# A change to a kernel

A Trainium2 kernel in Tile. Each change is traced through the code before it is run; then its result is given, and at the end why.

## The inputs

The reference program's inputs, by name, type and shape:

~~~text
x: float32 [4, 256, 256]
fside_BxSxS_0: float32 [4, 256, 256]
cond_512: float32 [4, 64]
L0_cond_w: float32 [256]
L0_cond_u: float32 [256]
L0_attn_w_qkv: float32 [256, 8192]
L0_attn_w_z: float32 [256, 4096]
L0_attn_w_b: float32 [256, 32]
L0_attn_w_a: float32 [256, 32]
L0_attn_conv_w: float32 [8192, 4]
L0_attn_dt_bias: float32 [32]
L0_attn_a_log: float32 [32]
L0_attn_norm_w: float32 [128]
L0_attn_w_out: float32 [4096, 256]
L0_cond2_w: float32 [256]
L0_cond2_u: float32 [256]
L0_ffn_gate_w: float32 [64, 256]
L0_ffn_gate_bias: float32 [64]
L0_ffn_w1: float32 [64, 64, 256]
L0_ffn_w2: float32 [64, 256, 64]
L0_ffn_shared_up: float32 [256, 256]
L0_ffn_shared_down: float32 [256, 256]
L1_cond_w: float32 [256]
L1_cond_u: float32 [256]
L1_attn_W_in: float32 [1024, 256]
L1_attn_conv_w: float32 [512, 512]
L1_attn_W_x: float32 [160, 512]
L1_attn_W_dt: float32 [512, 128]
L1_attn_b_dt: float32 [512]
L1_attn_D: float32 [512]
L1_attn_W_out: float32 [256, 512]
L1_cond2_w: float32 [256]
L1_cond2_u: float32 [256]
L1_ffn_w_router: float32 [256, 8]
L1_ffn_w_fc: float32 [8, 256, 256]
L1_ffn_w_proj: float32 [8, 256, 256]
~~~

## The kernel

This version passes the check below. Parts that the changes do not touch are left out, as marked.

~~~python
import itertools
from contextlib import ExitStack
import numpy as np
import concourse.bass as bass
import concourse.tile as tile
from concourse import mybir
from concourse._compat import with_exitstack
F32 = mybir.dt.float32
F32R = mybir.dt.float32r
BF16 = mybir.dt.bfloat16
AF = mybir.ActivationFunctionType
ALU = mybir.AluOpType
AX = mybir.AxisListType
PSUM = bass.MemoryType.PSUM
DRAM = bass.MemoryType.DRAM
P = 128
B, T, C = 4, 256, 256
NTOK = B * T
NH = 16
BIG = 3.0e38
IDENT, LT, SL, MASK = range(4)
GROUP, HALVES = 2, 2
UNITS = GROUP * HALVES
PENDING = 9
VO, ACC, VN, TWICE = 2, 2, 1, ("wkq",)
OO, RE, ST, ZS = 2, 1, 1, 1
BANKS = {"keys": 1, "prepare": 2, "values": 1, "complete": 1, "finish": 2, "output": 1}
AHEAD = 7
# ... lines 29 to 35 stand in the diff
NEXT_TAGS = {"vo0", "vo1", "back_attn0", "back_attn1", "back_kq", "back_k_tok"}
EARLY_BANKS = {"prepare", "values", "complete"}
URGENT = None
def _constants():
    r = np.arange(P)[:, None]
    c = np.arange(P)[None, :]
    m = np.zeros((P, 4, P), np.float32)
    m[:, IDENT] = r == c
    m[:, LT] = r <= c
    m[:, SL] = r > c
    m[:, MASK] = np.where(r > c, -1.0e30, 0.0)
    return m
def _indicators():
    m = np.zeros((32, 4, P), np.float32)
    for p in range(4):
        m[3 + 3 * p : 6 + 3 * p, p] = -1.0
    return m.reshape(32, 4 * P)
def _lower8():
# ... lines 54 to 61 left out
def _lay_out(i):
# ... lines 63 to 69 left out
    wu = [i[f"{n}_{v}"] for n in ("L0_cond", "L0_cond2", "L1_cond", "L1_cond2") for v in "wu"]
    d["wu"] = np.ascontiguousarray(np.stack(wu).reshape(4, 2, 2, P).transpose(3, 0, 1, 2))
    qkv = _rows(i["L0_attn_w_qkv"])
    kq = [qkv[:, :, at : at + 2048].reshape(P, 2, NH, P) for at in (2048, 0)]
    d["wkq"] = np.ascontiguousarray(np.concatenate(kq, 3).transpose(2, 0, 1, 3))
    wv = qkv[:, :, 4096:].reshape(P, 2, NH, 256)
    d["wv"] = np.ascontiguousarray(wv.transpose(2, 0, 1, 3))
    wz = _rows(i["L0_attn_w_z"]).reshape(P, 2, NH, 256)
    d["wz"] = np.ascontiguousarray(wz.transpose(2, 0, 1, 3))
    wo = i["L0_attn_w_out"].reshape(NH, 2, P, C)
# ... lines 80 to 93 left out
    d["mixT"] = _rows(i["L1_attn_conv_w"].T)
    d["dskip"] = np.ascontiguousarray(i["L1_attn_D"].reshape(4, P).T)
    d["woutT"] = _rows(i["L1_attn_W_out"].T)
    d["router"] = _rows(i["L1_ffn_w_router"])
    fc = i["L1_ffn_w_fc"].reshape(8, 2, P, C)
    pj = i["L1_ffn_w_proj"].reshape(8, 2, P, C)
    fp = np.stack([fc, pj], 1)
    d["fcpj"] = np.ascontiguousarray(fp.transpose(0, 3, 1, 2, 4))
    return d
def _over(ap, axis, n):
    ap = ap.unsqueeze(axis)
    shape = list(ap.shape)
    shape[axis] = n
    return ap.to_broadcast(shape)
class Unit:
    def __init__(self, group, h, s, at, w):
        self.group, self.h, self.s, self.w, self.loads = group, h, s, w, s == 0
        self.tag = f"{h}_{s}"
# ... lines 112 to 128 stand in the diff
        nc = self.nc
        keep = self.keep = ctx.enter_context(tc.tile_pool(name="keep", bufs=1))
        self.xT = keep.tile([P, 2, NTOK], F32, name="sb_xT", tag="xT")
        self.act = [
            keep.tile([P, 2, NTOK], F32R, name=f"act{n}", tag=f"act{n}") for n in ("hi", "lo")
        ]
        self.neghalf = keep.tile([P, 4], F32, name="neghalf", tag="neghalf")
        nc.vector.memset(self.neghalf, -0.5)
        self.dram = ctx.enter_context(tc.tile_pool(name="dram", bufs=1, space=DRAM))
        self.rpool = ctx.enter_context(tc.tile_pool(name="rpool", bufs=2))
        self.scr = ctx.enter_context(tc.tile_pool(name="scr", bufs=1))
        self.ratios = [
            self.dram.tile([P, 2, NTOK], F32, name=f"ratio{c}", tag=f"ratio{c}") for c in range(4)
        ]
    def load(self, *names):
        for name in names:
            to = self.keep.tile(list(self.t[name].shape), F32, name=f"sb_{name}", tag=name)
            self.nc.sync.dma_start(out=to, in_=self.t[name])
            setattr(self, name, to)
    def split(self, x, hi, lo, first, second):
        if first is self.nc.scalar:
            first.copy(hi, x)
        else:
            first.tensor_scalar(hi, x, 1.0, 0.0, ALU.mult, ALU.add)
        second.tensor_tensor(lo, x, hi.bitcast(F32), ALU.subtract)
    def product(self, ps, pairs, start=True, stop=True):
        n = len(pairs)
        for k, ((ah, al), (bh, bl)) in enumerate(pairs):
            mm = self.nc.tensor.matmul
            mm(ps, ah, bh, start=start and k == 0, stop=False)
            mm(ps, ah, bl, start=False, stop=False)
            mm(ps, al, bh, start=False, stop=stop and k == n - 1)
    def const(self, at):
        return self.ident if at == IDENT else self.consts[:, at, :]
    def cond_scalars(self):
# ... lines 164 to 166 left out
        nc.scalar.activation(tf, tf, AF.Exp, scale=-1.0)
# ... lines 168 to 176 left out
        nc.scalar.activation(ew, self.wu[:, :, 0, :], AF.Exp)
        nc.scalar.activation(ew, ew, AF.Exp, scale=-1.0)
# ... lines 179 to 194 left out
    def ratio_piece(self, c, cc, b):
        nc = self.nc
        cols = slice(b * T, b * T + T)
        def new(n, shape=(P, 2, T)):
            return self.scr.tile(list(shape), F32, name=f"{n}_{c}_{cc}_{b}", tag=n)
        f = self.rpool.tile([P, T], F32, name=f"f_{c}_{cc}_{b}", tag="f")
# ... lines 201 to 204 left out
        X = E
        if c == 1:
            nc.sync.dma_start(out=X[:, 0], in_=self.euk[cc][:, cols])
        else:
            u = self.wu[:, c, 1, cc : cc + 1]
            nc.vector.tensor_scalar(X[:, 0], f, u, 30.0, ALU.add, ALU.min)
            nc.scalar.activation(X[:, 0], X[:, 0], AF.Exp)
# ... lines 212 to 222 left out
    def first_act(self):
# ... lines 224 to 226 left out
        halves = [slice(s * 512, s * 512 + 512) for s in range(2)]
        self.act0 = [[scratch(f"vo{cc}", f"act{cc}{s}", [P, 512], VO) for cc in range(2)] for s in range(2)]
        def load_f(name, cc, s):
            f = scratch("back_kq", name, [P, 512], 2)
            nc.sync.dma_start(out=f, in_=self.t["fT"][:, cc, halves[s]])
            return f
        def exp_u(c, cc, f, x):
            nc.vector.tensor_scalar(x, f, self.wu[:, c, 1, cc : cc + 1], 30.0, ALU.add, ALU.min)
            return nc.scalar.activation(x, x, AF.Exp).ins
# ... lines 236 to 238 left out
        nc.sync.dma_start(out=self.xT[:, :, halves[0]], in_=self.t["xT"][:, :, halves[0]])
        self.cond_scalars()
        for s in range(2):
            if s:
                nc.sync.dma_start(out=self.xT[:, :, halves[1]], in_=self.t["xT"][:, :, halves[1]])
                f = {(cc, 1): load_f(f"f{cc}1", cc, 1) for cc in range(2)}
            Es, num = [], []
            for cc in range(2):
                E = scratch("o", f"E{cc}{s}", [P, 2, 512], OO)
                nc.vector.tensor_scalar_min(E[:, 0], f[cc, s], 30.0)
                nc.scalar.activation(E[:, 0], E[:, 0], AF.Exp)
                nc.gpsimd.tensor_tensor(E[:, 1], E[:, 0], f[cc, s], ALU.mult)
                nc.sync.dma_start(out=self.ek[cc][:, :, halves[s]], in_=E)
                Es.append(E)
            Xs = [scratch("R", f"X{cc}{s}", [P, 2, 512], PENDING) for cc in range(2)]
            for cc, X in enumerate(Xs):
                last = exp_u(0, cc, f[cc, s], X[:, 0])
                nc.gpsimd.tensor_tensor(X[:, 1], X[:, 0], f[cc, s], ALU.mult)
            den, r, w = (scratch("R", f"{n}{s}", [P, 1024], PENDING) for n in ("den", "r", "w"))
            for cc, (E, X) in enumerate(zip(Es, Xs)):
# ... lines 259 to 264 left out
                num.append(F[:, 1])
            sig = [scratch(f"back_attn{cc}", f"sig{cc}{s}", [P, 512], 2) for cc in range(2)]
            with self.tc.issue_after(last):
                for cc in range(2):
                    nc.scalar.activation(sig[cc], self.xT[:, cc, halves[s]], AF.Sigmoid)
# ... lines 270 to 272 left out
            nc.scalar.activation(r, r, AF.Exp, scale=-1.0)
            nc.vector.tensor_tensor(den, den, r, ALU.mult)
            nc.vector.scalar_tensor_tensor(w, den, 2.0, r, ALU.subtract, ALU.mult)
            for cc in range(2):
# ... lines 277 to 287 left out
                self.split(act, *(a[:, cc, halves[s]] for a in self.act), nc.scalar, nc.vector)
            yield
        for s in range(2):
            for cc in range(2):
# ... lines 292 to 294 left out
                nc.sync.dma_start(out=self.euk[cc][:, halves[s]], in_=x)
        yield
    def conditioned(self, c, s, new):
# ... lines 298 to 300 left out
        for cc in range(2):
# ... lines 302 to 306 left out
            self.split(to, *(a[:, cc, cols] for a in self.act), nc.scalar, nc.vector)
            full.append(to)
        return full
    def gates(self):
# ... lines 311 to 317 left out
        nc.scalar.activation(na, self.dta[:, 1, :], AF.Exp)
# ... lines 319 to 321 left out
        for s in range(2):
            bank = scratch("finish", f"gates{s}", [P, 512])
            for t in range(4):
                for k in range(2):
                    nc.tensor.matmul(
                        bank[:, t * 64 : t * 64 + 64],
# ... lines 328 to 332 left out
            got = bank[:, :256].rearrange("p (b n w h) -> p n w h b", b=2, n=2, w=2)
            y = scratch("state", f"y{s}", [P, 2, 32, 2], ST)
            beta = scratch("rest", f"beta{s}", [P, 2, 32, 2], RE)
            for n in range(2):
                nc.scalar.activation(beta[:, n], got[:, n, 0], AF.Exp, scale=-1.0)
# ... lines 338 to 344 left out
            tmp = scratch("zs", f"softplus{s}", [P, 4, P], ZS)
            e, w, d, z = (tmp[:, k, :] for k in range(4))
            nc.vector.scalar_tensor_tensor(e, y, -1.0, y, ALU.mult, ALU.min)
            nc.scalar.activation(e, e, AF.Exp)
# ... lines 349 to 364 left out
            bank = scratch("finish", f"rows{s}", [P, 512])
            rows, fromstart, toend = (bank[:, k * P : k * P + P] for k in range(3))
# ... lines 367 to 377 left out
            nc.scalar.activation(flat(self.eG[:, s]), fromstart, AF.Exp)
            nc.scalar.activation(flat(self.decE[:, s]), toend, AF.Exp)
            yield
    def decay_operands(self):
# ... lines 382 to 389 left out
        indic = self.scratch("acc", "indic", [32, 512], ACC)
        nc.sync.dma_start(out=indic, in_=self.t["indic"])
        self.ones = keep.tile([P, 1], F32, name="ones", tag="ones")
        nc.gpsimd.memset(self.ones, 1.0)
        for n in range(4):
# ... lines 395 to 397 left out
            nc.scalar.copy(self.gr[n][:32, :], indic)
        for n in range(2):
            nc.gpsimd.memset(self.T64[n][:64], 0.0)
    def attention(self, between):
        nc, tc = self.nc, self.tc
        with ExitStack() as es:
            def pool(name, **kw):
                return es.enter_context(tc.tile_pool(name=name, bufs=1, reuse_waits="tile", **kw))
            self.early = pool("early", side="right")
            self.next = pool("next", side="right")
            self.ap = pool("ap")
            self.early_banks = pool("psum0", space=PSUM)
            self.banks = pool("psum1", space=PSUM)
            def load(name, to):
                nc.sync.dma_start(out=to, in_=self.t[name])
                return to
            first, gates = self.first_act(), self.gates()
            next(first)
            self.load("convw", "normw")
            self.consts = load("consts", self.scratch("vn", "consts", [P, 4, P], VN))
            self.wba = load("wba", self.scratch("wba", "wba", [P, 2, 64], 1))
            self.dta = load("dta", self.scratch("dta", "dta", [P, 2, 32], 1))
            self.ident = self.keep.tile([P, P], F32, name="ident", tag="ident")
# ... lines 421 to 429 stand in the diff
                    {
                        name: self.dram.tile(list(shape), F32, name=f"{name}_{h}_{x}", tag=f"{name}_{h}_{x}")
                        for name, shape in KEPT_SHAPES.items()
                    }
                    for h in range(NH)
                ]
                for x in range(HALVES)
            ]
            def together(*streams):
                streams = list(streams)
                while streams:
                    streams = [x for x in streams if next(x, self) is not self]
            def prepared(n):
# ... lines 443 to 455 stand in the diff
                    streams.append(self.output(units[n - 2]))
                if 0 < n <= len(units):
                    streams.append(self.finish(units[n - 1]))
# ... lines 459 to 471 stand in the diff
                together(*streams)
                if between.get(n):
                    with tc.issue_after(self.latest):
                        for f in between[n]:
                            f()
            together(self.route.half(1))
    def pool_of(self, tag):
        if tag in BANKS:
            return self.early_banks if tag in EARLY_BANKS else self.banks
        return self.early if tag in EARLY_TAGS else self.next if tag in NEXT_TAGS else self.ap
    def scratch(self, tag, name, shape, bufs=None, dtype=F32):
        bufs = bufs or BANKS[tag]
        return self.pool_of(tag).tile(shape, dtype, name=f"{name}_first", tag=tag, bufs=bufs)
    def tile(self, u, shape, name, bufs=1, dtype=F32, tag=None):
        tag = tag or name
        return self.pool_of(tag).tile(shape, dtype, name=f"{name}_{u.tag}", tag=tag, bufs=bufs)
    def bank(self, u, use, shape=(P, 512)):
        return self.pool_of(use).tile(list(shape), F32, name=f"{use}_{u.tag}", tag=use, bufs=BANKS[use])
    def weights(self, u, *names):
        nc = self.nc
        if not u.loads:
            return
        for name in names:
            tag, bufs = ("rawz", 1) if name == "wz" else ("raw", 2)
            raw = self.tile(u, [P, 2, 256], f"raw{name}", bufs=bufs, tag=tag)
            nc.sync.dma_start(out=raw, in_=self.t[name][u.h])
# ... lines 498 to 501 left out
            self.split(raw, *u.w[name], nc.gpsimd, nc.gpsimd)
    def convolved(self, u, use, wT, at, ci):
        nc = self.nc
        ps = self.bank(u, use)
        self.linear(ps, wT, at, self.act, u.cols)
        psv = ps.rearrange("p (b t) -> p b t", b=2)
        acc = self.tile(u, [P, 2, T], "acc", ACC)
        nc.scalar.activation(acc, psv, AF.Copy, scale=self.convw[:, ci, 3:4])
        for d in (1, 2, 3):
            nc.vector.scalar_tensor_tensor(
                acc[:, :, d:],
                psv[:, :, : T - d],
                self.convw[:, ci, 3 - d : 4 - d],
                acc[:, :, d:],
# ... lines 516 to 518 left out
        return acc
    def square(self, u, x, total):
        sq = self.tile(u, [P, P], "sqo", 2)
        self.nc.scalar.activation(sq, x, AF.Square, accum_out=total)
    def decays(self, units):
        nc = self.nc
        for u in units:
            u.decays = []
            for n in range(2):
                at = 2 * u.s + n
                gl, gr = self.gl[at], self.gr[at]
                rows = self.G[u.s, n * 64 + 4 * u.h : n * 64 + 4 * u.h + 4]
                nc.sync.dma_start(out=gl[3:15, :], in_=rows.rearrange("p k t -> (p k) t"))
                nc.sync.dma_start(
                    out=gr[:3, :].rearrange("k (p t) -> k p t", p=4),
                    in_=rows.rearrange("p k t -> k p t"),
                )
                ps = self.bank(u, "prepare", (P, 4, P))
                nc.tensor.matmul(ps, self.identb, _over(self.maskb, 1, 4), start=True, stop=False)
                flat = ps.rearrange("p q d -> p (q d)")
                nc.tensor.matmul(flat, gl, gr, start=False, stop=True)
                u.decays.append(self.tile(u, [P, 4, P], f"attn{n}", KEPT))
                nc.scalar.activation(u.decays[n], ps, AF.Exp)
        yield
    def lead(self, u, keys, prepare):
        yield from self.keys(u, keys)
        yield from self.prepare(u, prepare)
    def keys(self, u, use="keys"):
        nc, h = self.nc, u.h
        self.weights(u, "wkq")
        u.kq = [self.tile(u, [P, 2, 2, P], f"kq{n}", KQ) for n in range(2)]
        for j, first in enumerate((NH, 0)):
            acc = self.convolved(u, use, u.w["wkq"], j, first + h)
            for n in range(2):
                nc.scalar.activation(u.kq[n][:, :, j, :], acc[:, :, n * P : n * P + P], AF.Silu)
            yield
        nc.sync.dma_start(out=self.kept[u.s][h]["kq"], in_=u.kq[1])
    def prepare(self, u, use="prepare"):
        nc, h, s = self.nc, u.h, u.s
        ident = self.const(IDENT)
        heads = slice(2 * h, 2 * h + 2)
        def new(*args, **kw):
# ... lines 561 to 566 stand in the diff
        for b in range(2):
            nc.tensor.transpose(sums[:, b * P : b * P + P], kq[0][:, b, 0, :], ident)
        nc.scalar.copy(k_tok, sums[:, : 2 * P].rearrange("p (b d) -> p b d", b=2))
        nc.sync.dma_start(out=self.kept[s][h]["k_tok"], in_=k_tok)
        ss = sums[:, 2 * P : 2 * P + 8].rearrange("p (n b j) -> p n b j", n=2, b=2)
        for n in range(2):
            sq = new([P, 2, 2, P], "sq")
            nc.scalar.activation(sq, kq[n], AF.Square)
            for b in range(2):
                for j in range(2):
                    nc.tensor.matmul(
                        ss[:, n, b, j : j + 1], sq[:, b, j, :], self.ones, start=True, stop=True
                    )
        yield
        k2, n1, n2 = (new([P, 2, 2], name, 2) for name in ("k2", "n1", "n2"))
        nc.vector.tensor_scalar_add(k2, ss[:, :, :, 0], 1e-6)
        q2 = new([P, 2, 2], "q2", 2)
        nc.vector.tensor_scalar(q2, ss[:, :, :, 1], 1e-6 * P, 1e-12 * P, ALU.mult, ALU.add)
        u.qeps = new([P, 2, 2, 2], "qeps", PENDING + 1)
        nc.gpsimd.tensor_copy(u.qeps, _over(q2, 2, 2))
        nc.vector.reciprocal(n2, k2)
        nc.gpsimd.tensor_tensor(n1, k2, self.neghalf.rearrange("p (n b) -> p n b", n=2), ALU.pow)
        u.minus = new([P, 2, 2], "minus", PENDING + 1)
        nc.vector.scalar_tensor_tensor(u.minus, k2, -1.0, n1, ALU.mult, ALU.mult)
        c1 = new([P, 2, 2, 2], "c1", 2)
        nc.gpsimd.tensor_tensor(c1, _over(n2, 2, 2), self.nbeta[:, s, :, heads, :], ALU.mult)
        u.cE = new([P, 2, 2], "cE", PENDING + 1)
        nc.gpsimd.tensor_tensor(u.cE, c1[:, 0], self.decE[:, s, 0, heads, :], ALU.mult)
        u.eG = self.eG[:, s, 1, heads, :]
        yield
        u.R = new([P, 8, P], "R", PENDING)
        attn = u.decays
        for n in range(2):
# ... lines 600 to 603 left out
        for n in range(2):
            ps = self.bank(u, use)
            for b in range(2):
                nc.tensor.matmul(
                    ps[:, b * 256 : b * 256 + 256],
                    kq[n][:, b, 0, :],
                    kq[n][:, b].rearrange("p j d -> p (j d)"),
# ... lines 611 to 618 left out
            nc.sync.dma_start(out=self.kept[s][h][f"attn{n}"], in_=attn[n])
            yield
        for q in range(4):
            at = slice(32 * q, 32 * q + 32)
            nc.sync.dma_start(out=u.group.Rd[at, u.at, :], in_=u.R[at, :, at])
        yield
    def urgent(self, steps):
        while True:
            with self.tc.high_priority(URGENT):
                if next(steps, self) is self:
                    return
            yield
    def invert(self, g):
        nc = self.nc
        def new(name, shape=(P, 32, 32), bufs=1, tag=None):
            name, tag = f"{name}_{g.tag}", tag or name
            return self.pool_of(tag).tile(list(shape), F32, name=name, tag=tag, bufs=bufs)
        R = new("Rt")
        nc.vector.transpose(R, g.Rd.rearrange("p a i -> p i a"))
        Y = new("Y")
        nc.gpsimd.memset(Y, 0.0)
# ... lines 640 to 646 stand in the diff
                size = shape[1] * shape[2]
                tmp = new(name, (P, 256))[:, :size].rearrange("p (i c) -> p i c", c=shape[2])
                below = Y[:, m + 1 :, first:past]
                engine.tensor_tensor(
                    tmp,
                    R[:, m + 1 :, m : m + 1].to_broadcast(shape),
                    Y[:, m : m + 1, first:past].to_broadcast(shape),
                    ALU.mult,
                )
                engine.tensor_tensor(below, below, tmp, ALU.add)
            if m % 3 == 2:
                yield
        g.T32, g.X32 = new("T32"), new("X32")
        nc.vector.transpose(g.X32.rearrange("p a i -> p i a"), Y)
        for u in g.units:
            for q in range(4):
                at = slice(32 * q, 32 * q + 32)
                nc.sync.dma_start(out=u.R[at, :, at], in_=g.X32[at, u.at, :])
        nc.vector.transpose(g.T32.rearrange("p a c -> p c a"), Y.rearrange("p i c -> p c i"))
        yield
    def values(self, u):
        nc, h = self.nc, u.h
        self.weights(u, "wv")
        vo = u.vo = [self.tile(u, [P, 2, 2, P], f"vo{n}", VO) for n in range(2)]
        for v in range(2):
            acc = self.convolved(u, "values", u.w["wv"], v, 2 * NH + 2 * h + v)
            nc.scalar.activation(acc, acc, AF.Silu)
            yield
            ps = self.bank(u, "values")
            for n in range(2):
                for b in range(2):
                    at = (2 * n + b) * P
                    nc.tensor.transpose(
                        ps[:, at : at + P], acc[:, b, n * P : n * P + P], self.const(IDENT)
                    )
            psv = ps.rearrange("p (n b d) -> p n b d", n=2, b=2)
            for n in range(2):
                for b in range(2):
                    scale = u.minus[:, n, b : b + 1]
                    nc.scalar.activation(vo[n][:, v, b], psv[:, n, b], AF.Copy, scale=scale)
            yield
    def complete(self, u):
        nc, h, s, g = self.nc, u.h, u.s, u.group
        ident = self.const(IDENT)
        def new(*args, **kw):
            return self.tile(u, *args, **kw)
        def lv():
            return self.bank(u, "complete", (P, 4, P))
        u.back = {}
        for name, shape in KEPT_SHAPES.items():
            u.back[name] = new(list(shape), f"back_{name}", BACK)
            nc.sync.dma_start(out=u.back[name], in_=self.kept[s][h][name])
# ... lines 699 to 703 left out
        def small(lo, size):
            return lv().rearrange("p a d -> p (a d)")[lo : lo + size, : 8 * size].rearrange(
# ... lines 706 to 712 left out
        for a, b in ((0, 1), (2, 3)):
# ... lines 714 to 716 left out
            nc.scalar.copy(U[b], ps)
        yield
        for a, b in ((0, 1), (2, 3)):
# ... lines 720 to 722 left out
            nc.scalar.copy(X[a, :, b], ps)
        b = quarter[1]
        ps = small(32, 32)
        blocks(ps, X32[b], U[b])
        nc.scalar.copy(T64[b, :, :32], ps)
        yield
        a, b = slice(0, 64), slice(64, 128)
        ps = small(64, 64)
        blocks(ps, X[a, :, b], T64[a])
        nc.scalar.copy(T64[b], ps)
        yield
        ps = small(0, 64)
        blocks(ps, T64[b], X[b, :, b])
        nc.scalar.copy(X[a, :, b], ps)
        yield
    def finish(self, u):
        nc, h, s = self.nc, u.h, u.s
        ident = self.const(IDENT)
        def new(*args, **kw):
            return self.tile(u, *args, **kw)
        def lv():
            return self.bank(u, "finish", (P, 4, P))
# ... lines 745 to 764 left out
        ps = problems(lambda p: X[:, p, :], vob(vo[0]))
        vn = new([P, 4, P], "vn", VN)
        nc.scalar.copy(vn, ps)
# ... lines 768 to 774 left out
        ps = lv()
        flat = ps.rearrange("p q d -> p (q d)")
        for b in range(2):
            nc.tensor.matmul(
                flat[:, b * 256 : b * 256 + 256], u.back["k_tok"][:, b, :], by_batch[b], start=True, stop=True
            )
        nc.scalar.copy(state.rearrange("p b v d -> p (b v) d"), ps)
        yield
        ps = problems(lambda p: u.back["attn0"][:, p, :], vn)
        nc.scalar.copy(vob(o[:, 0]), ps)
# ... lines 785 to 787 left out
        def with_state(j):
            ps = lv()
            flat = ps.rearrange("p q d -> p (q d)")
            for b in range(2):
                nc.tensor.matmul(
                    flat[:, b * 256 : b * 256 + 256],
                    u.back["kq"][:, b, j, :],
# ... lines 795 to 799 left out
        ps = with_state(0)
# ... lines 801 to 814 left out
        ps = problems(lambda p: X[:, 4 + p, :], rest)
        vn = new([P, 4, P], "vn", VN)
        nc.scalar.copy(vn, ps)
        yield
        qs_sb = new([P, 4, P], "rest", RE)
        nc.vector.tensor_tensor(vb(qs_sb), qs, _over(u.eG, 3, P), ALU.mult)
        ps = problems(lambda p: u.back["attn1"][:, p, :], vn)
        nc.vector.tensor_tensor(vob(o[:, 1]), ps, qs_sb, ALU.add)
        yield
        norm(1)
        yield
    def output(self, u):
        nc = self.nc
        self.weights(u, "wz")
        if u.loads:
            u.w["wo"] = self.tile(u, [P, 2, 256], "wo")
            nc.sync.dma_start(out=u.w["wo"], in_=self.t["wo"][u.h])
        zs = self.tile(u, [P, 2, 512], "zs", ZS)
        for v in range(2):
            ps = self.bank(u, "output")
            self.linear(ps, u.w["wz"], v, self.act, u.cols)
            nc.scalar.activation(zs[:, v, :], ps, AF.Silu)
            yield
        for v in range(2):
            ps = self.bank(u, "output")
            for b in range(2):
                for n in range(2):
                    at = (2 * b + n) * P
                    nc.tensor.transpose(ps[:, at : at + P], u.o[:, n, v, b, :], self.const(IDENT))
            z = zs[:, v, :]
            nc.vector.scalar_tensor_tensor(z, ps, self.normw, z, ALU.mult, ALU.mult)
            yield
        for cc in range(2):
            ps = self.bank(u, "output")
            at = slice(cc * P, cc * P + P)
            for v in range(2):
                nc.tensor.matmul(
                    ps, u.w["wo"][:, v, at], zs[:, v, :], start=v == 0, stop=v == 1
                )
            to = self.xT[:, cc, u.cols]
            self.latest = nc.vector.tensor_tensor(to, to, ps, ALU.add).ins
            yield
    def linear(self, ps, wT, at, rhs, cols, start=True, stop=True):
# ... lines 858 to 861 left out
        self.product(ps, pairs, start, stop)
    def ranks(self, gt, eq, rank, x, lower8):
        nc = self.nc
        other, own = _over(x, 2, 8), _over(x, 3, 8)
        nc.vector.tensor_tensor(gt, other, own, ALU.is_gt)
        nc.vector.tensor_tensor(eq, other, own, ALU.is_equal)
# ... lines 868 to 881 left out
    def rows_out(self, rows, s, ps, wT, w, n):
# ... lines 883 to 885 left out
        nc.scalar.copy(wT, ps[:n, :])
        nc.sync.dma_start(out=rows[:, s * 512 : s * 512 + 512], in_=wT)
    def add_to_x(self, acc, half):
        for cc in range(2):
            ps = acc[cc, half]
            to = self.xT[:, cc, half * 512 : half * 512 + 512]
            self.nc.vector.tensor_tensor(to, to, ps, ALU.add)
    def weighted_square(self, pool, ps, wb, name):
# ... lines 894 to 900 left out
        parts = [pool.tile([P, 512], F32R, name=f"hw{n}_{name}", tag=f"hw{n}") for n in ("hi", "lo")]
        self.split(hw, *parts, nc.scalar, nc.gpsimd)
        return parts
    def parts(self, pool, x, name, first, second, **kw):
        shape = list(x.shape)
        hl = [pool.tile(shape, F32R, name=f"{name}{n}", tag=f"{kw.get('tag', name)}{n}") for n in ("hi", "lo")]
        self.split(x, *hl, first, second)
        return hl
    def down(self, acc, hw, w, **kw):
        for cc in range(2):
            at = slice(cc * P, cc * P + P)
            self.product(acc[cc], [([x[:, at] for x in w], hw)], **kw)
    def experts64(self, late, between):
        nc, tc, t = self.nc, self.tc, self.t
        halves = [slice(0, 512), slice(512, 1024)]
        with ExitStack() as es:
            def pool(name, bufs, side="right", **kw):
                return es.enter_context(
                    tc.tile_pool(name=name, bufs=bufs, side=side, reuse_waits="tile", **kw)
# ... lines 920 to 922 left out
            for k in range(2):
                accp.append(pool(f"facc{k}", 1, "left", space=PSUM))
                psp.append(pool(f"fps{k}", 2, "left", space=PSUM))
# ... lines 926 to 931 left out
            acc = {
                (cc, half): accp[half].tile([P, 512], F32, name=f"acc{cc}{half}", tag=f"acc{cc}")
# ... lines 934 to 936 left out
            count = itertools.count()
            def bank(name):
                n = next(count)
                k = n // 2 % 2 if n > FEW + 2 else 0
                return psp[k].tile([P, 512], F32, name=name, tag="h")
            raw, parts = {}, {}
            def weights(pair):
                if pair not in parts:
                    q, j = divmod(pair, 4)
# ... lines 946 to 952 left out
            def shared(half):
                for m in range(2):
                    ps = bank(f"hs{m}{half}")
                    self.linear(ps, sup, m, self.act, halves[half])
                    hw = self.weighted_square(hp, ps, None, f"s{m}{half}")
                    to = [acc[cc, half] for cc in range(2)]
                    self.down(to, hw, [x[:, m, :] for x in sdn], start=m == 0, stop=False)
            def routed(pair, half):
# ... lines 961 to 964 left out
                for e in range(2):
                    row = self.route.rows[2 * pair + e : 2 * pair + e + 1, halves[half]]
# ... lines 967 to 969 left out
                ps = bank(f"h{name}")
                self.linear(ps, w1, 0, self.act, halves[half])
                hw = self.weighted_square(hp, ps, wb, name)
                to = [acc[cc, half] for cc in range(2)]
# ... lines 974 to 978 left out
            for n, (pair, half) in enumerate(order):
# ... lines 980 to 982 left out
                if pair == 31:
                    self.add_to_x(acc, half)
                    self.conditioned(2, half, late.new)
                with tc.issue_after(self.latest):
                    for f in between.get(n, ()):
                        f()
    def gated_mix(self, late):
        nc, tc = self.nc, self.tc
        with ExitStack() as es:
            wp = es.enter_context(tc.tile_pool(name="gm", bufs=1, reuse_waits="tile"))
            banks = {
                use: es.enter_context(
                    tc.tile_pool(name=f"gm{use}", bufs=bufs, space=PSUM, reuse_waits="tile")
                )
                for use, bufs in (("in", 3), ("mix", 2), ("out", 2), ("route", 1))
            }
            def bank(use, name):
                return banks[use].tile([P, 512], F32, name=name, tag="ps")
            route = self.route = Route8(self, late, bank)
            for half in range(2):
# ... lines 1003 to 1005 left out
                zs = wp.tile([P, 4, 512], F32, name=f"zsl1{half}", tag="zsl1", bufs=1)
                for m in range(8):
                    ps = bank("in", f"in{m}{half}")
                    self.linear(ps, late.winT, m, self.act, cols)
                    if m < 4:
                        self.split(ps, *(x[:, m] for x in xi), nc.scalar, nc.vector)
                    else:
                        nc.scalar.activation(zs[:, m - 4], ps, AF.Silu)
                for m in range(4):
                    ps = bank("mix", f"mix{m}{half}")
                    self.linear(ps, late.mixT, m, xi, slice(0, 512))
                    z = zs[:, m]
# ... lines 1018 to 1020 left out
                    self.split(z, *(x[:, m, :] for x in y), nc.scalar, nc.gpsimd)
                for cc in range(2):
                    ps = bank("out", f"out{cc}{half}")
# ... lines 1024 to 1027 left out
    def experts8(self, out, wp):
        nc, tc, t = self.nc, self.tc, self.t
        halves = [slice(0, 512), slice(512, 1024)]
        with ExitStack() as es:
            hp = es.enter_context(tc.tile_pool(name="eh", bufs=4, reuse_waits="tile"))
            accp, psp = [], []
            for k in range(2):
                for pools, name, bufs in ((accp, "eacc", 1), (psp, "eps", 2)):
                    pools.append(
                        es.enter_context(
                            tc.tile_pool(
# ... lines 1039 to 1042 left out
            count = itertools.count()
            acc = {
                (cc, half): accp[half].tile([P, 512], F32, name=f"eacc{cc}{half}", tag=f"acc{cc}")
# ... lines 1046 to 1055 left out
            for start in range(0, 8, FEW8):
                for half, cols in enumerate(halves):
                    for e in range(start, min(8, start + FEW8)):
# ... lines 1059 to 1062 left out
                        for m in range(2):
                            name = f"e{e}{half}{m}"
                            n = next(count)
# ... lines 1066 to 1069 left out
                            self.down(
                                [acc[cc, half] for cc in range(2)],
# ... lines 1072 to 1076 left out
                        if e == 7:
                            self.add_to_x(acc, half)
                            nc.sync.dma_start(out=out[:, :, cols], in_=self.xT[:, :, cols])
    def spread(self, c, at, step):
        out = {}
        for n, piece in enumerate(self.ratio_pieces(c)):
            out.setdefault(at + n * step, []).append(lambda p=piece: self.ratio_piece(*p))
        return out
class Route64:
    def __init__(self, p):
        self.p = p
        self.rows = p.dram.tile([64, NTOK], F32, name="rows64", tag="rows64")
        small = p.scratch("gate", "gate", [P, 256], 1)
        self.gate = small[:, :128].rearrange("p (k e) -> p k e", k=2)
        self.bias = small[:, 128:192]
        self.lower8 = small[:, 192:].rearrange("p (a b) -> p a b", a=8)
        for to, name in ((self.gate, "gateT"), (self.bias, "gateb"), (self.lower8, "lower8")):
            p.nc.sync.dma_start(out=to, in_=p.t[name])
    def half(self, s):
# ... lines 1096 to 1098 left out
        act = p.conditioned(1, s, lambda *_: views.pop(0))
        yield
        bank = p.scratch("keys", f"logits{s}", [P, 512])
# ... lines 1102 to 1107 left out
        nc.scalar.activation(scores, p.logits(bank, act, self.gate, 64), AF.Sigmoid)
# ... lines 1109 to 1136 left out
        p.latest = nc.vector.tensor_tensor(sb, sb, _over(total, 2, 64), ALU.mult).ins
        bank = p.scratch("keys", f"turned{s}", [P, 512])
        p.rows_out(self.rows, s, bank, room[3][:64, 512:], sb, 64)
        yield
class Late:
    def __init__(self, p):
        self.p, self.es = p, ExitStack()
    def __enter__(self):
        p, tc, nc = self.p, self.p.tc, self.p.nc
        wp = self.es.enter_context(tc.tile_pool(name="late", bufs=1, reuse_waits="tile"))
        self.cond = self.es.enter_context(tc.tile_pool(name="cond", bufs=2, reuse_waits="tile"))
# ... lines 1148 to 1155 left out
    def loads(self):
        p, nc = self.p, self.p.nc
        def load(name, i):
            raw = self.wp.tile([P, p.t[name].shape[2]], F32, name=f"{name}_{i}", tag="raw", bufs=2)
            nc.sync.dma_start(out=raw, in_=p.t[name][:, i])
            p.split(raw, *(x[:, i] for x in getattr(self, name)), nc.gpsimd, nc.gpsimd)
# ... lines 1162 to 1164 left out
    def new(self, tag, name, shape):
        return self.cond.tile(shape, F32, name=name, tag=tag)
    def __exit__(self, *args):
        return self.es.__exit__(*args)
class Route8:
    def __init__(self, p, late, bank):
        self.p, self.late, self.bank = p, late, bank
        self.rows = p.dram.tile([8, NTOK], F32, name="rows8", tag="rows8")
        new = late.cond.tile
        self.w = new([P, 2, 8], F32, name="sb_router", tag="router", bufs=1)
        self.lower8 = new([P, 8, 8], F32, name="sb_lower8", tag="lower8", bufs=1)
        for to, name in ((self.w, "router"), (self.lower8, "lower8")):
            p.nc.sync.dma_start(out=to, in_=p.t[name])
    def half(self, s):
        p, nc = self.p, self.p.nc
        act = p.conditioned(3, s, self.late.new)
        def new(name, shape):
            return self.late.cond.tile(shape, F32, name=f"{name}{s}", tag=name, bufs=1)
        bank = self.bank("route", f"logits8{s}")
        lg, rank, m8 = new("lg", [P, 4, 8]), new("rank8", [P, 4, 8]), new("m8", [P, 4])
        gt, eq = (new(n, [P, 4, 8, 8]) for n in ("gt8", "eq8"))
        nc.vector.tensor_copy(lg, p.logits(bank, act, self.w, 8))
# ... lines 1187 to 1190 left out
        nc.scalar.activation(lg, lg, AF.Exp)
# ... lines 1192 to 1195 left out
        bank = self.bank("route", f"turned8{s}")
        p.rows_out(self.rows, s, bank, new("wT8", [8, 512]), lg, 8)
@with_exitstack
def program(ctx: ExitStack, tc: tile.TileContext, t, out):
    p = Program(ctx, tc, t)
    p.attention(p.spread(1, 22, 1))
    with Late(p) as late:
        between = {**p.spread(2, 2, 4), **p.spread(3, 37, 3)}
        for n, f in enumerate(late.loads()):
            between.setdefault(18 + 4 * n, []).append(f)
        p.experts64(late, between)
        wp = ctx.enter_context(
            tc.tile_pool(name="ew", bufs=FEW8 + 1, side="right", reuse_waits="tile")
# ... lines 1209 to 1211 left out
def kernel(**inputs):
    import concourse.bacc as bacc
    from concourse.bass_utils import run_bass_kernel_spmd
# ... lines 1215 to 1226 left out
~~~

## The check

Each version is built for the chip and then run in the instruction-level simulator with its race detector on. The run must end, and the outputs must be finite and agree with the reference within bounds. A version can fail by a data race, a semaphore race, a deadlock, NaN or inf, wrong values, a read of memory that it has not written, or a refusal by the build. The simulator fills memory that was never written with NaN and refuses most reads of bytes that still belong to an earlier tile. Tile gives a tile its slot at its first write; tiles of one tag take their slots in the order in which the code first writes them, while other ready work may be reordered; a deadlock over slots is found when the kernel is built.

## Change 1, to the kernel above

~~~diff
--- before.py
+++ after.py
@@ -29,7 +29,8 @@
 KEPT, BACK, KQ = 3, 2, 2
 KEPT_SHAPES = {"attn0": (P, 4, P), "attn1": (P, 4, P), "kq": (P, 2, 2, P), "k_tok": (P, 2, P)}
 EARLY = 2
-SPLIT = 6
+RAMP = 2
+SPLIT, FIRST_SPLIT = 6, 6
 FEW, FEW8 = 8, 3
 EARLY_TAGS = {"wkqhi", "wkqlo", "k_tok", "kq0", "kq1", "attn0", "attn1", "Rd", "Rt", "Y", "X32", "T32", "tmp", "tmpp"}
 EARLY_TAGS |= {"wvhi", "wvlo", "acc", "U", "raw", "sq", "k2", "n1", "n2", "q2", "c1"}
@@ -112,17 +113,22 @@
         self.cols = slice(s * 512, s * 512 + 512)
         self.at = slice(at * 8, at * 8 + 8)
 class Group:
-    def __init__(self, g):
-        self.tag = f"g{g}"
-        self.units = []
-        for h in range(g * GROUP, g * GROUP + GROUP):
-            w = {}
-            for s in range(HALVES):
-                self.units.append(Unit(self, h, s, len(self.units), w))
-        if g == NH // GROUP - 1:
+    def __init__(self, tag, heads, halves, own):
+        self.tag, self.units = f"g{tag}", []
+        w = {h: {} for h in heads}
+        for h, s in itertools.product(heads, halves):
+            self.units.append(Unit(self, h, s, len(self.units), w[h]))
+        if own:
             self.units.sort(key=lambda u: u.s)
             for u in self.units:
                 u.w, u.loads = {}, True
+    @staticmethod
+    def all():
+        last = NH // GROUP - 1
+        out = [Group(f"0{s}", range(GROUP), [s], True) for s in range(HALVES)]
+        for g in range(1, last + 1):
+            out.append(Group(g, range(GROUP * g, GROUP * g + GROUP), range(HALVES), g == last))
+        return out
 class Program:
     def __init__(self, ctx, tc, t):
         self.ctx, self.tc, self.nc, self.t = ctx, tc, tc.nc, t
@@ -421,9 +427,7 @@
             nc.gpsimd.tensor_copy(self.ident, self.consts[:, IDENT, :])
             self.decay_operands()
             next(gates)
-            next(first)
-            next(gates)
-            groups = [Group(g) for g in range(NH // GROUP)]
+            groups = Group.all()
             units = [u for g in groups for u in g.units]
             self.kept = [
                 [
@@ -443,13 +447,23 @@
                 if n % 2 == 0:
                     yield from self.urgent(self.decays(units[n : n + 2]))
                 yield from self.prepare(units[n])
-            together(self.decays(units[:4:2]), self.lead(units[0], "keys", "prepare"), self.lead(units[2], "values", "output"))
             next(first)
-            together(self.decays(units[1:4:2]), self.lead(units[1], "keys", "prepare"), self.lead(units[3], "values", "output"))
+            next(gates)
+            together(
+                self.urgent(self.decays(units[:2])),
+                self.urgent(self.lead(units[0], "keys", "prepare")),
+                self.urgent(self.lead(units[1], "values", "output")),
+            )
+            together(
+                self.urgent(self.invert(groups[0])),
+                self.decays(units[2:4]),
+                self.lead(units[2], "keys", "prepare"),
+                self.lead(units[3], "values", "output"),
+            )
+            next(first)
             together(self.keys(units[UNITS]))
-            more = (x for n in range(UNITS, AHEAD) for x in prepared(n))
-            keys = (x for n in range(UNITS, AHEAD) for x in self.keys(units[n + 1]))
-            together(self.urgent(self.invert(groups[0])), more, keys)
+            starts = {sum(len(x.units) for x in groups[:g]): g for g in range(len(groups))}
+            ahead = UNITS
             for n in range(len(units) + 2):
                 streams = []
                 if n > 1:
@@ -459,13 +473,13 @@
                 if n < len(units):
                     streams.append(self.complete(units[n]))
                     streams.append(self.values(units[n]))
-                g, last = divmod(n + EARLY, UNITS)
-                if last == 0 and 0 < g < len(groups):
-                    streams.append(self.urgent(self.invert(groups[g])))
-                if n + AHEAD < len(units):
-                    streams.append(prepared(n + AHEAD))
-                if n + AHEAD + 1 < len(units):
-                    streams.append(self.keys(units[n + AHEAD + 1]))
+                if n + EARLY in starts:
+                    streams.append(self.urgent(self.invert(groups[starts[n + EARLY]])))
+                while ahead < min(n + AHEAD + 1, n * RAMP + UNITS + RAMP, len(units)):
+                    streams.append(prepared(ahead))
+                    if ahead + 1 < len(units):
+                        streams.append(self.keys(units[ahead + 1]))
+                    ahead += 1
                 if n == len(units):
                     self.route = Route64(self)
                     streams.append(self.route.half(0))
@@ -561,6 +575,9 @@
             return self.tile(u, *args, **kw)
         if u is u.group.units[0]:
             u.group.Rd = self.tile(u.group, [P, 32, 32], "Rd")
+            size = 8 * len(u.group.units)
+            if size < 32:
+                nc.gpsimd.memset(u.group.Rd[:, size:, :], 0.0)
         kq = u.kq
         k_tok = new([P, 2, P], "k_tok", KQ)
         sums = self.bank(u, use)
@@ -640,7 +657,11 @@
         nc.gpsimd.memset(Y.rearrange("p i c -> p (i c)")[:, ::33], 1.0)
         yield
         for m in range(31):
-            for engine, first, past, name in ((nc.vector, 0, min(m + 1, SPLIT), "tmp"), (nc.gpsimd, SPLIT, m + 1, "tmpp")):
+            split = FIRST_SPLIT if len(g.units) == GROUP else SPLIT
+            for engine, first, past, name in (
+                (nc.vector, 0, min(m + 1, split), "tmp"),
+                (nc.gpsimd, split, m + 1, "tmpp"),
+            ):
                 if past <= first:
                     continue
                 shape = [P, 31 - m, past - first]
~~~

### Trace

1. The diff, in order.
 - Constants: `RAMP = 2` is added, and `FIRST_SPLIT` equals `SPLIT` at 6.
 - `Group`: takes heads, halves and own. `Group.all()` splits the first group into two groups of two units, tags `g00` and `g01`. This touches unit order, `at`, `w` and `loads`.
 - Start of `attention`: the second `next(first)` and `next(gates)` move below the definitions.
 - Lead-in: two `together` calls with other unit pairs. `invert(groups[0])` moves into the second, the third `next(first)` moves after it, and the old `more`/`keys` ramp is removed. Tags kq, attn, Rd, R, and the banks.
 - Main loop: inversions come from `starts`, and a `while ahead < ...` loop appends prepare and key streams.
 - `prepare`: a memset of `Rd[:, size:, :]` for small groups.
 - `invert`: `split` is chosen by group size.

2. `Group.all()`. Groups are g00 = (0,s0),(1,s0); g01 = (0,s1),(1,s1); then seven groups of four: 2+2+28 = 32 units in 9 groups. The `at` values in the small groups are 0:8 and 8:16, inside the 32 of `Rd`. With `own`, each of the four first units gets `w = {}` and `loads = True`, so `weights` fills its own dict before `u.w["wkq"]` is read. Head 2 onward shares `w[h]`, filled by the s=0 unit, which comes first. The last group is still sorted by s, after `at` has been set. This holds.

3. Moved generators. `first` is advanced three times and `gates` twice, as before. The second advance of both precedes any unit work, so `self.act` and `self.G` for both halves are issued before `keys` and `decays`. The third advance writes `euk`, whose printed reader is `ratio_piece(1, ...)`, spread from iteration 22. That order holds. The scratch of the third part is left out.

4. First `together`. `decays(units[:2])` has its only yield at the end, so one `next` sets `u.decays` for both units. Both have s=0 and share `gl[0], gl[1]`; the second refill is ordered behind the first matmul by Tile's tracking. `lead` runs all of `keys` before `prepare`, so `kq` is full there. `urgent` advances its generator one step per call. Closed.

5. Second `together`. attn has `KEPT` = 3 slots: units 0 and 1 hold two, unit 2 takes the third, and unit 3 waits for unit 0, whose reads and store were issued in the first `together`. `Rd` has one slot: `invert(groups[0])` issues `nc.vector.transpose(R, g.Rd...)` in its first step, before `prepare(units[2])` writes the new `Rd`. No cycle.

6. The `Rd` memset. size = 16, so columns 16:32 of dim 1 are zeroed across 128 partitions by gpsimd in SBUF, which is legal. Columns 0:16 come from the two units' DMAs, four 32-partition blocks each. The transpose then reads only written bytes. Since the split is 6 in both cases, `invert` computes the same products. Closed.

7. `starts` = {0:0, 2:1, 4:2, 8:3, ..., 28:8}. Inversions fall at n=0 (g01), n=2 (units 4 to 7), n=6 (units 8 to 11), up to n=26. Group 0 was inverted in the lead-in. Each runs two iterations before its first `complete`. `X32`/`T32` have one slot: the write for g01 at n=0 waits for `complete(1)` at n=1, which does not need g01. No cycle.

8. The `while` by hand, from ahead = 4.
 - n=0: limit min(8, 0+4+2, 32) = 6. Streams prepared(4), keys(5), prepared(5), keys(6).
 - n=1: limit min(9, 8) = 8. prepared(6), keys(7), prepared(7), keys(8).
 - n=2: limit 10. prepared(8), keys(9), prepared(9), keys(10).
 - n=3: limit 11, one pair; n=10: limit 18, prepared(17), keys(18).
 - n=24: limit 32, prepared(31), and no keys because 32 is past the end.
 Units 4 to 7 are prepared by the end of n=1, in time for step 7. R at n=2 covers units 1 to 9 once unit 0 is finished: nine slots, enough.

9. Is `keys(5)` done before `prepare(5)` in n=0, now that both are streams of one `together`? `together` takes one `next` from each stream in list order per round. Round 1: complete(0), values(0), invert(g01), then prepared(4), whose step is `urgent(self.decays(units[4:6]))`, then keys(5), prepared(5), keys(6).

10. Round 1 of keys(5). It allocates `u.kq`, then for j=0 runs `nc.scalar.activation(u.kq[n][:, :, j, :], ..., AF.Silu)` for n = 0 and 1. The `yield` stands inside the j loop, so keys(5) stops with only `[:, :, 0, :]` written. The j=1 half comes in round 2.

11. Round 1 of prepared(5). 5 is odd, so `if n % 2 == 0` is skipped and `prepare(units[5])` starts at once. Before its first `yield` it runs the transposes of `kq[0][:, b, 0, :]`, which are written, and then `nc.scalar.activation(sq, kq[n], AF.Square)` on the full [P, 2, 2, P]. The `[:, :, 1, :]` half, 2 x 128 fp32 per partition, has no earlier write under this tile. `matmul(ss[:, n, b, j : j + 1], sq[:, b, j, :], ...)` then consumes j=1 as well.

12. Can the scheduler save this? Tile takes dependencies from traced order. The Square is traced before the j=1 Silu, so the Silu becomes a write after that read, and nothing makes the Square wait for it. The slot, one of `KQ` = 2, was used by earlier units' kq, so the bytes still belong to an earlier tile and the simulator refuses the read.

13. Could slots deadlock first at build? keys(6) in round 1 wants a third kq slot while units 4 and 5 hold both. It waits for prepare(4), which needs the "prepare" banks, sq, k_tok and R, none held by keys(6). keys(6) may hold acc slots, which prepare(4) does not need; its "keys" bank is released once acc is formed. No cycle is seen.

14. Weighing. Group layout, `Rd` padding, attn slots and inversion order hold. Doubling streams in n=0, 1 and 2 puts an odd unit's `prepare` in the same round as the first half of its `keys`. The first case, unit 5 at n=0, is fixed by traced order and independent of schedule. The forecast is a refused read of kq bytes this tile has not yet written.

Verdict before the run: it reads memory that it has not written, or goes out of bounds (chance of passing: 4 in 100).

### Result

The version read memory that it had not written, or went out of bounds.

~~~text
RuntimeError: Attempt to read data for sbuf tensor kq0_2_1_1296 (id: 262) accessed memory that's potentially conflicting with
  - kq0_1_1_816 (line 501, id: 142)
~~~

## Trying a fix

Steps 10 to 12 found it. `kq0_2_1` (line 1296, id 262) is unit 5's tile, read by `prepare` at n = 0 while its j = 1 half is unwritten; `kq0_1_1` (line 501, id 142) is unit 3's, the slot's earlier owner.

~~~diff
--- before.py
+++ after.py
@@ -476,9 +476,8 @@
                 if n + EARLY in starts:
                     streams.append(self.urgent(self.invert(groups[starts[n + EARLY]])))
-                while ahead < min(n + AHEAD + 1, n * RAMP + UNITS + RAMP, len(units)):
-                    streams.append(prepared(ahead))
-                    if ahead + 1 < len(units):
-                        streams.append(self.keys(units[ahead + 1]))
-                    ahead += 1
+                more = range(ahead, min(n + AHEAD + 1, n * RAMP + UNITS + RAMP, len(units)))
+                streams.append(x for m in more for x in prepared(m))
+                streams.append(x for m in more if m + 1 < len(units) for x in self.keys(units[m + 1]))
+                ahead = more.stop
                 if n == len(units):
                     self.route = Route64(self)
~~~

Two chained streams replace the parallel ones. `prepared(4)` yields at least six times, so `prepare(5)` starts in round 7 at the earliest, after `keys(5)` ended in round 3; units 7 and 9 follow the same count. The ramp still covers 2, 2, 2, then 1. `keys(6)` waits for unit 4's slot, which `prepare(4)` frees without needing acc. R needs nine slots at most beside finished units. The remaining risk is a hidden wrong value or race in the new first groups. Chance of passing: 85 in 100.

The patched version passed the check.

The run confirms that chaining ends the refused read and that nothing else in the change fails the check; the patched version was not run on a chip. It cures the fault and gives up the round-by-round interleaving of two units' prepares. Moving the `yield` of `keys` from inside the j loop to after it could serve too, untested; it cannot simply be dropped, since it is the only one and makes `keys` a generator. The count of six yields for `prepared(4)` is of the printed lines; lines 600 to 603 and 611 to 618 of `prepare` are left out, and a further `yield` there would only start `prepare(5)` in a later round. "line 1296" is wrong: 1296 is a suffix of the tile's name, and the message prints no line for that tile.

## Why change 1 failed

The check's rule that most reads of bytes still belonging to an earlier tile are refused decides the case. The dependency follows the traced order, so a write traced after the read cannot feed it. Before the change the ramp chained its prepares and its keys as two streams, and each later iteration added at most one of each. By the code a chip would square unit 3's stale values for unit 5; not run.

The trace in hindsight. Steps 8 to 12 decided it. Step 2 is false at "Head 2 onward shares `w[h]`": the last group is built with `g == last`, so heads 14 and 15 get `u.w, u.loads = {}, True`, and only heads 2 to 13 share. This does not touch the finding. Step 7's readers of `X32` and `T32` in `complete` stand partly in left-out lines. The failing run reached a read, so the slot deadlock weighed in step 13 did not stop the build. The patched version keeps the group layout, the `Rd` padding, the lead-in and `starts` as the change wrote them, and it passed, so none of these held a second fault that the check can show.

To carry over. When a change puts several units' producer and consumer generators into one round-robin, run the first round by hand: a consumer may start after only the producer's first `yield`, with the tile half written.
